# A change to a kernel

A Trainium2 kernel in Tile for eight cores. Each change is traced through the code before it is run; then its result is given, and at the end why.

## The inputs

From the reference program:

~~~python
kernel_name = 'mk_adaln_d1_jaxref_r8_f9248b'
_drawn_inputs = setup_float32
def setup_float32(seed: int=0):
    np.random.seed(seed)
    _w = jnp.asarray
    def _L0_attn_setup():
        import jax, jax.numpy as jnp
        import numpy as np
        D_MODEL, D_QKV, N_HEADS = (128, 64, 16)
        key = jax.random.key(0)
        k_x, k_qkv, k_out = jax.random.split(key, 3)
        X = jax.random.normal(k_x, (2, 256, D_MODEL), dtype=jnp.float32)
        W_qkv = jax.random.normal(k_qkv, (D_MODEL, 3 * D_QKV * N_HEADS), dtype=jnp.float32) * D_MODEL ** (-0.5)
        W_out = jax.random.normal(k_out, (D_QKV * N_HEADS, D_MODEL), dtype=jnp.float32) * (D_QKV * N_HEADS) ** (-0.5)
        return {'X': X, 'W_qkv': W_qkv, 'W_out': W_out}
    _L0_attn_in = _L0_attn_setup()
    def _L0_ffn_setup():
        import jax, jax.numpy as jnp
        import numpy as np
        E = 8
        TOP_K = 2
        DIM = 128
        HID = 256
        key = jax.random.key(0)
        k1, k2, k3, k4, k5 = jax.random.split(key, 5)
        s = 0.02
        x = jax.random.normal(k1, (2, 256, DIM), dtype=jnp.float32)
        Wg = jax.random.normal(k2, (DIM, E), dtype=jnp.float32) * s
        W1 = jax.random.normal(k3, (E, DIM, HID), dtype=jnp.float32) * s
        W2 = jax.random.normal(k4, (E, DIM, HID), dtype=jnp.float32) * s
        W3 = jax.random.normal(k5, (E, HID, DIM), dtype=jnp.float32) * s
        return {'x': x, 'Wg': Wg, 'W1': W1, 'W2': W2, 'W3': W3}
    _L0_ffn_in = _L0_ffn_setup()
    _L0_c = _w((lambda *s: np.random.randn(*s).astype(np.float32) * 0.05)(1, 128))
    _L0_wmod = _w((lambda *s: np.random.randn(*s).astype(np.float32) * 0.05)(128, 6 * 128) * 128 ** (-0.5))
    _d = {'L0_attn_X': _L0_attn_in['X'], 'L0_attn_W_qkv': _L0_attn_in['W_qkv'], 'L0_attn_W_out': _L0_attn_in['W_out'], 'L0_ffn_Wg': _L0_ffn_in['Wg'], 'L0_ffn_W1': _L0_ffn_in['W1'], 'L0_ffn_W2': _L0_ffn_in['W2'], 'L0_ffn_W3': _L0_ffn_in['W3'], 'L0_c': _L0_c, 'L0_wmod': _L0_wmod}
    _x0 = _d['L0_attn_X']
    _d['L0_attn_X'] = jax.random.normal(jax.random.fold_in(jax.random.key(0), 1), (1, 2048, 128), dtype=_x0.dtype)
    del _x0
    return _d
def setup_float32(seed=0):
    import zlib
    import numpy as np
    out = dict(_drawn_inputs(seed))
    spreads = {}
    factors = {'L0_ffn_Wg': 8.0, 'L0_ffn_W1': 8.0, 'L0_ffn_W2': 8.0, 'L0_ffn_W3': 8.0}
    for name, (base, spread) in spreads.items():
        noise = np.random.default_rng([zlib.crc32(name.encode()), seed]).standard_normal(out[name].shape)
        drawn = base * np.exp(spread * noise) if base else spread * noise
        out[name] = jnp.asarray(drawn.astype(out[name].dtype))
    for name, factor in factors.items():
        out[name] = (out[name] * factor).astype(out[name].dtype)
    return out
def setup_inputs():
    return {k: jnp.asarray(v).astype(jnp.bfloat16) for k, v in setup_float32(0).items()}
~~~

## The kernel

This version passes the check below. Parts that the changes do not touch are left out, as marked.

~~~python
import math
from concourse import mybir, bass
from concourse.kernels.custom_comms.mesh import tile_mesh_allgather_device, tile_mesh_alltoall_device
F32 = mybir.dt.float32
BF16 = mybir.dt.bfloat16
U32 = mybir.dt.uint32
AF = mybir.ActivationFunctionType
ALU = mybir.AluOpType
ET = mybir.EngineType
GROUPS = [list(range(8))]
NB = 4
RD_LO, RD_HI = math.exp(-60.0), math.exp(40.0)
T = 64
WARM = (27, 4, 3, 2)
TAIL_WARM = (22, 24, 14, 12)
def input_shard_spec():
    return {"L0_attn_W_qkv": (None, ("core_a", "core_b", "hbm"))}
def kernel(tc, ins, outs):
    nc = tc.nc
    x, wqkv, wout = ins["L0_attn_X"], ins["L0_attn_W_qkv"], ins["L0_attn_W_out"]
    wg, w1, w2, w3 = ins["L0_ffn_Wg"], ins["L0_ffn_W1"], ins["L0_ffn_W2"], ins["L0_ffn_W3"]
    c, wmod = ins["L0_c"], ins["L0_wmod"]
    out = outs[0]
    xv = x[:].rearrange("b (p t) d -> p (b t) d", t=16)
    xh = x[:].rearrange("b (h p t) d -> (b h) p t d", h=2, t=16)
    outv = out[:].rearrange("b (p t) d -> p (b t) d", t=16)
    with tc.sbuf_pool(name="cst", bufs=1) as cst, \
# ... lines 28 to 34 left out
        x_sb = cst.tile([128, 6, 128], BF16, name="x_sb")
        w_sb = cst.tile([128, 384], BF16, name="w_sb")
        c_col = cst.tile([128, 1], BF16, name="c_col")
        wm_sb = cst.tile([128, 768], BF16, name="wm_sb")
        wo_sb = cst.tile([128, 8, 128], BF16, name="wo_sb")
        wg_sb = cst.tile([128, 8], BF16, name="wg_sb")
        w1_sb = cst.tile([128, 8, 256], BF16, name="w1_sb")
        w2_sb = cst.tile([128, 8, 256], BF16, name="w2_sb")
        w3_sb = cst.tile([128, 16, 128], BF16, name="w3_sb")
        xo_sb = cst.tile([T, NB, 128], BF16, name="xo_sb")
        nc.scalar.dma_start(out=c_col[:], in_=c[:].rearrange("a p -> p a"))
        nc.sync.dma_start(out=x_sb[:, 0:2, :], in_=xv[:, 0:2, :])
        nc.scalar.dma_start(out=w_sb[:], in_=wqkv[:, :])
        nc.sync.dma_start(out=x_sb[:, 2:4, :], in_=xv[:, 2:4, :])
        nc.sync.dma_start(out=wm_sb[:, 0:256], in_=wmod[:, 0:256])
        pid = nc.sync.partition_id()
        nc.sync.dma_start(out=x_sb[:, 4:5, :], in_=xv[:, bass.ds(pid + 4, 1), :])
        nc.sync.dma_start(out=x_sb[0:64, 5:6, :],
                          in_=xh[bass.ds(pid % 2, 1), :, bass.ds(pid // 2 + 12, 1), :].rearrange("h p t d -> (h p) t d"))
        nc.sync.dma_start(out=wm_sb[:, 256:768], in_=wmod[:, 256:768])
        def late_loads(after):
            first = nc.sync.dma_start(out=wo_sb[:], in_=wout[:, :].rearrange("(r p) d -> p r d", p=128))
            tc.add_manual_dep(first.ins, after.ins.name, mybir.DependencyInfo(mybir.DependencyClass.Sync, mybir.DependencyReason.DATA),
                              reason="the exchange of the normalised tokens goes first")
            nc.sync.dma_start(out=w3_sb[:], in_=w3[:].rearrange("e (b p) d -> p (e b) d", p=128))
            nc.sync.dma_start(out=wg_sb[:], in_=wg[:, :])
            nc.sync.dma_start(out=w1_sb[:], in_=w1[:].rearrange("e d h -> d e h"))
            nc.sync.dma_start(out=w2_sb[:], in_=w2[:].rearrange("e d h -> d e h"))
            half, ti = pid // 4, pid % 4
            for b in range(NB):
                nc.sync.dma_start(out=xo_sb[:, b:b + 1, :],
                                  in_=xh[bass.ds(half, 1), :, bass.ds(ti + 4 * b, 1), :].rearrange("h p t d -> (h p) t d"))
        ident_f = cst.tile([128, 128], F32, name="ident_f")
        ident = cst.tile([128, 128], BF16, name="ident")
        epsc = cst.tile([128, 1], F32, name="epsc")
        mhalf = cst.tile([128, 4], F32, name="mhalf")
        iota8 = cst.tile([128, 8], F32, name="iota8")
        v_aug = cst.tile([128, 16, 2, 65], BF16, name="v_aug")
# ... lines 73 to 79 left out
        for e in range(8):
            nc.gpsimd.memset(iota8[:, e:e + 1], float(e))
        ones = cst.tile([T, 128], BF16, name="ones")
        nc.gpsimd.memset(ones[:], 1.0)
        onef = cst.tile([128, 1], F32, name="onef")
        nc.gpsimd.memset(onef[:], 1.0)
        warm = cst.tile([128, 128], BF16, name="warm")
        nc.vector.memset(warm[:], 0.0)
        qz = cst.tile([128, 2, 2048], BF16, name="qz")
        nc.vector.memset(qz[64:128, 0, :], 0.0)
        nc.vector.memset(qz[0:64, 1, 0:1024], 0.0)
        kT = cst.tile([128, 2048], BF16, name="kT")
        hT0 = cst.tile([128, 512], BF16, name="hT0")
        hTo = [cst.tile([128, n], BF16, name=f"hTo{n}") for n in (128, 64)]
        hTg = [cst.tile([128, 8, n], BF16, name=f"hTg{n}") for n in (128, 64)]
        hn = cst.tile([128, 6, 128], BF16, name="hn")
        st = cst.tile([128, 6, 6], F32, name="st")
        mv = cst.tile([128, 6, 2], F32, name="mv")
        rs = cst.tile([128, 6], F32, name="rs")
        ec = cst.tile([128, 1], F32, name="ec")
        sc = cst.tile([128, 1], BF16, name="sc")
        modc = cst.tile([128, 6], F32, name="modc")
        opc = cst.tile([128, 6], F32, name="opc")
        wq = cst.tile([128, 3, 128], BF16, name="wq")
        nmr = cst.tile([128, 1], F32, name="nmr")
        nc.gpsimd.tensor_copy(out=wq[:], in_=w_sb[:].rearrange("p (m t) -> p t m", t=3))
        def own(t):
            return slice(0, 64 if t == 5 else 128)
        def stats(t):
            nc.vector.bn_stats(out=st[own(t), t, :], in_=x_sb[own(t), t, :])
        def aggr(t):
            nc.vector.bn_aggr(out=mv[own(t), t, :], in_=st[own(t), t, :])
        def rstd(ts):
            nc.scalar.activation(out=rs[:, ts], in_=mv[:, ts, 1], func=AF.Ln, bias=epsc[:])
            nc.scalar.activation(out=rs[:, ts], in_=rs[:, ts], func=AF.Exp, scale=-0.5)
        def normalize(t, eng):
            eng.tensor_scalar(out=hn[own(t), t, :], in0=x_sb[own(t), t, :], scalar1=mv[own(t), t, 0:1], scalar2=rs[own(t), t:t + 1],
                              op0=ALU.subtract, op1=ALU.mult)
        def transposes(dst, ts, warm_after=0):
            ps_t = psm.tile([128, 512], BF16, name="ps_t", tag="m")
            cols = 0
            for t in ts:
                n = own(t).stop
                nc.tensor.transpose(out=ps_t[:, cols:cols + n], in_=hn[own(t), t, :], identity=ident[own(t), own(t)])
                cols += n
                keep_warm(warm_after)
            return lambda: nc.vector.tensor_scalar(out=dst, in0=ps_t[:, 0:cols], scalar1=opc[:, 1:2], scalar2=modc[:, 0:1],
                                                   op0=ALU.mult, op1=ALU.add)
        def hT(g, lo=0, hi=4):
            if g == 0:
                return hT0[:, 128 * lo:128 * hi]
            if g == 3:
                return hTg[1][:, 2 * lo:2 * hi, :].rearrange("p r t -> p (r t)")
            return hTg[0][:, 4 * (g - 1) + lo:4 * (g - 1) + hi, :].rearrange("p r t -> p (r t)")
        def proj(t, g, lo=0, hi=4, pool=psm, tag="m"):
            ps = pool.tile([128, 512], F32, name="ps_p", tag=tag)
            nc.tensor.matmul(out=ps[:, 128 * lo:128 * hi], lhsT=wq[:, t, :], rhs=hT(g, lo, hi), start=True, stop=True)
            return ps
        def proj_v(g):
            ps_v = psm.tile([128, 4, 128], F32, name="ps_v", tag="m")
            for i in range(4):
                nc.tensor.matmul(out=ps_v[:, i, :], lhsT=hT(g, i, i + 1), rhs=wq[:, 2, :], start=True, stop=True)
            nc.vector.tensor_copy(out=v_aug[:, 4 * g:4 * g + 4, :, 0:64], in_=ps_v[:].rearrange("p i (h d) -> p i h d", h=2))
        def q_evac(ps, g, lo, hi, copy):
            for h in range(2):
                r = slice(64 * h, 64 * h + 64)
                copy(qz[r, h, 512 * g + 128 * lo:512 * g + 128 * hi], ps[r, 128 * lo:128 * hi])
        ps_w = pss.tile([128, 2, 512], F32, name="ps_w", tag="s")
        def keep_warm(n):
            for _ in range(n):
                nc.tensor.matmul(out=ps_w[:, 0, 0:128], lhsT=warm[:], rhs=warm[:], start=True, stop=True)
        def k_evac(ps, g, cuts=(0, 512)):
            for lo, hi in zip(cuts, cuts[1:]):
                last = nc.vector.tensor_copy(out=kT[:, 512 * g + lo:512 * g + hi], in_=ps[:, lo:hi])
            return last
        nc.scalar.preload_act_table_set("natural_log_exp_and_others")
        nc.scalar.activation(out=ec[:], in_=c_col[:], func=AF.Exp, scale=-1.0)
        keep_warm(WARM[0])
        for t in (0, 1):
            stats(t)
        for t in (0, 1):
            aggr(t)
        rstd(slice(0, 2))
        nc.vector.tensor_scalar(out=ec[:], in0=ec[:], scalar1=1.0, scalar2=None, op0=ALU.add)
        nc.vector.reciprocal(out=ec[:], in_=ec[:])
        nc.vector.tensor_tensor(out=sc[:], in0=ec[:], in1=c_col[:], op=ALU.mult)
        for t in (2, 3):
            stats(t)
        for t in (2, 3):
            aggr(t)
        rstd(slice(2, 4))
        ps_mod = psm.tile([128, 512], F32, name="ps_mod", tag="m")
        for j in range(2):
            nc.tensor.matmul(out=ps_mod[:, j:j + 1], lhsT=wm_sb[:, j * 128:(j + 1) * 128], rhs=sc[:], start=True, stop=True)
        keep_warm(WARM[1])
        normalize(0, nc.vector)
        normalize(1, nc.vector)
        nc.vector.scalar_tensor_tensor(out=nmr[:], in0=mv[:, 3, 0:1], scalar=-1.0, in1=rs[:, 3:4], op0=ALU.mult, op1=ALU.mult)
        nc.vector.tensor_scalar(out=opc[:, 0:2], in0=ps_mod[:, 0:2], scalar1=1.0, scalar2=None, op0=ALU.add)
        nc.vector.tensor_copy(out=modc[:, 0:2], in_=ps_mod[:, 0:2])
        normalize(2, nc.gpsimd)
        nc.scalar.activation(out=hn[:, 3, :], in_=x_sb[:, 3, :], func=AF.Identity, scale=rs[:, 3:4], bias=nmr[:])
        evac_a = transposes(hT0[:, 0:256], (0, 1))
        evac_a()
        keep_warm(WARM[2])
        ps_q = proj(0, 0, 0, 2, pso, "o0")
        ps_k = proj(1, 0, 0, 2, pso, "o1")
        q_evac(ps_q, 0, 0, 2, lambda o, i: nc.scalar.activation(out=o, in_=i, func=AF.Copy))
        for t in (4, 5):
            stats(t)
        for t in (4, 5):
            aggr(t)
        nc.scalar.activation(out=rs[:, 4:5], in_=mv[:, 4:5, 1], func=AF.Ln, bias=epsc[:])
        nc.scalar.activation(out=rs[0:64, 5:6], in_=mv[0:64, 5:6, 1], func=AF.Ln, bias=epsc[0:64])
        nc.scalar.activation(out=rs[:, 4:5], in_=rs[:, 4:5], func=AF.Exp, scale=-0.5)
        nc.scalar.activation(out=rs[0:64, 5:6], in_=rs[0:64, 5:6], func=AF.Exp, scale=-0.5)
        nc.vector.tensor_copy(out=kT[:, 0:256], in_=ps_k[:, 0:256])
        evac_b = transposes(hT0[:, 256:512], (2, 3))
        evac_b()
        normalize(4, nc.vector)
        normalize(5, nc.vector)
        keep_warm(WARM[3])
        units = [(0, ((kt, i0, 2), (kt + 1, i0, 2))) for i0 in (0, 2) for kt in (0, 2)]
        units += [(0, ((kt, 0, 4),)) for kt in range(4, 16)]
        units += [(qb, ((kt, 0, 4),)) for qb in range(1, NB) for kt in range(16)]
        po, s_t, p_t = {}, {}, {}
        def emit_s(u):
            qb, pieces = units[u]
            s = pss.tile([128, 1024], F32, name="s", tag="s")
            s_t[u] = s
            o = 0
            for kt, i0, n in pieces:
                for h in range(2):
                    q0 = 512 * qb + 128 * i0
                    nc.tensor.matmul(out=s[:, o:o + 128 * n], lhsT=kT[:, kt * 128:(kt + 1) * 128],
                                     rhs=qz[:, h, q0:q0 + 128 * n], start=True, stop=True)
                    o += 128 * n
        def emit_exp(u):
            p = pp.tile([128, 1024], BF16, name="p", tag="p")
            p_t[u] = p
            nc.scalar.activation(out=p[:], in_=s_t.pop(u)[:], func=AF.Exp, scale=0.125)
        def emit_pv(u):
            qb, pieces = units[u]
            first = qb not in po
            if first:
                po[qb] = [pso.tile([128, 4, 65], F32, name=f"po{h}", tag=f"o{h}") for h in range(2)]
            p = p_t.pop(u)
            o = 0
            for j, (kt, i0, n) in enumerate(pieces):
                for h in range(2):
                    for i in range(n):
                        nc.tensor.matmul(out=po[qb][h][:, i0 + i, :], lhsT=p[:, o:o + 128], rhs=v_aug[:, kt, h, :],
                                         start=(first and j == 0 and i == 0), stop=(kt == 15), skip_group_check=True)
                        o += 128
        rd = cst.tile([128, NB, 2, 4], F32, name="rd")
        def norm_block(qb):
            att = wrk.tile([128, 4, 2, 64], BF16, name="att", tag="att")
            for h in range(2):
                nc.vector.reciprocal(out=rd[:, qb, h, :], in_=po[qb][h][:, :, 64])
            for h in range(2):
                nc.vector.tensor_tensor(out=att[:, :, h, :], in0=po[qb][h][:, :, 0:64],
                                        in1=rd[:, qb, h, :].unsqueeze(2).to_broadcast([128, 4, 64]), op=ALU.mult)
            return att
        recvs, fins = {}, {}
        def send_block(qb, att, sfx=""):
            ps_t = psm.tile([128, 512], BF16, name="ps_at", tag="m")
            for i in range(4):
                nc.tensor.transpose(out=ps_t[:, i * 128:(i + 1) * 128], in_=att[:, i, :, :].rearrange("p h d -> p (h d)"), identity=ident[:])
            attT = cst.tile([128, 8, T], BF16, name=f"attT{qb}{sfx}")
            nc.vector.tensor_copy(out=attT[:].rearrange("p (h i) t -> p i h t", h=2), in_=ps_t[:].rearrange("p (i h t) -> p i h t", i=4, h=2))
            recvs[qb] = cst.tile([128, 8, T], BF16, name=f"recv{qb}{sfx}")
            return attT
        def exchange(qb, attT):
            tile_mesh_alltoall_device(tc, recvs[qb][:], attT[:], replica_groups=GROUPS)
        def gather(qb, res, sfx=""):
            fins[qb] = cst.tile([T, 8, 128], BF16, name=f"fin{qb}{sfx}")
            tile_mesh_allgather_device(tc, fins[qb][:], res[:], "R p f -> S p R f", replica_groups=GROUPS)
        def ln2(qb):
            recv = recvs[qb]
            ps_o = psm.tile([128, 512], F32, name="ps_wo", tag="m")
            for r in range(8):
                nc.tensor.matmul(out=ps_o[0:T, 0:128], lhsT=recv[:, r, :], rhs=wo[:, r, :], start=(r == 0), stop=(r == 7))
            x2 = wrk.tile([T, 128], F32, name="x2", tag="x2")
            nc.vector.tensor_tensor(out=x2[:], in0=ps_o[0:T, 0:128], in1=xo_sb[:, qb, :], op=ALU.add)
            st2 = wrk.tile([T, 6], F32, name="st2", tag="st2")
            mv2 = wrk.tile([T, 2], F32, name="mv2", tag="mv2")
            rs2 = wrk.tile([T, 2], F32, name="rs2", tag="rs2")
            nc.vector.bn_stats(out=st2[:], in_=x2[:])
            nc.vector.bn_aggr(out=mv2[:], in_=st2[:])
            nc.vector.tensor_scalar(out=rs2[:, 0:1], in0=mv2[:, 1:2], scalar1=1e-5, scalar2=None, op0=ALU.add)
            nc.gpsimd.tensor_tensor(out=rs2[:, 1:2], in0=rs2[:, 0:1], in1=mhalf[0:T, 0:1], op=ALU.pow)
            h2 = wrk.tile([T, 128], F32, name="h2", tag="h2")
            nc.vector.tensor_scalar(out=h2[:], in0=x2[:], scalar1=mv2[:, 0:1], scalar2=rs2[:, 1:2], op0=ALU.subtract, op1=ALU.mult)
            return x2, h2
        def ffn_mm(ps, w, q, h2b):
            for e in range(4):
                for j in range(2):
                    nc.tensor.matmul(out=ps[:, e, j, :], lhsT=w[:, 4 * q + e, j * 128:(j + 1) * 128], rhs=h2b[:], start=True, stop=True)
        def top2(h2f):
            ps_l = psm.tile([128, 512], F32, name="ps_l", tag="m")
            nc.tensor.matmul(out=ps_l[0:T, 0:8], lhsT=h2f[:], rhs=wgf[:], start=True, stop=True)
            mx = wrk.tile([T, 8], F32, name="mx", tag="mx")
            ix = wrk.tile([T, 8], U32, name="ix", tag="ix")
            dd = wrk.tile([T, 2], F32, name="dd", tag="dd")
            oh = wrk.tile([T, 3, 8], F32, name="oh", tag="oh")
            lg = ps_l[0:T, 0:8]
            nc.vector.max(out=mx[:], in_=lg)
            nc.vector.tensor_tensor(out=dd[:, 0:1], in0=mx[:, 0:1], in1=mx[:, 1:2], op=ALU.subtract)
            nc.vector.max_index(out=ix[:], in_max=mx[:], in_values=lg)
            for j in range(2):
                nc.vector.tensor_scalar(out=oh[:, j, :], in0=iota8[0:T, :], scalar1=ix[:, j:j + 1], scalar2=None, op0=ALU.is_equal)
            nc.vector.tensor_tensor(out=oh[:, 2, :], in0=oh[:, 0, :], in1=oh[:, 1, :], op=ALU.subtract)
            return oh, dd
        def combine(oh, dd):
            cw = wrk.tile([T, 8], BF16, name="cw", tag="cw")
            dg = wrk.tile([T, T, 8], BF16, name="dg", tag="dg")
            nc.vector.scalar_tensor_tensor(out=cw[:], in0=oh[:, 2, :], scalar=dd[:, 1:2], in1=oh[:, 1, :], op0=ALU.mult, op1=ALU.add)
            nc.vector.tensor_tensor(out=dg[:], in0=id8[:], in1=cw[:].unsqueeze(1).to_broadcast([T, T, 8]), op=ALU.mult)
            return dg
        def spread(dg):
            ps_c = psm.tile([128, T, 8], F32, name="ps_c", tag="m")
            nc.tensor.matmul(out=ps_c[:].rearrange("p t e -> p (t e)"), lhsT=ones[:], rhs=dg[:].rearrange("p t e -> p (t e)"), start=True, stop=True)
            return ps_c
        def weigh(acts, ps_c, q):
            nc.vector.tensor_tensor(out=acts[:, 4 * q:4 * q + 4], in0=acts[:, 4 * q:4 * q + 4],
                                    in1=ps_c[:, :, 4 * q:4 * q + 4].rearrange("p t e -> p e t").unsqueeze(2).to_broadcast([128, 4, 2, T]), op=ALU.mult)
        def h2_tiles():
            return (wrk.tile([128, T], F32, name="h2f", tag="h2f"), wrk.tile([128, T], BF16, name="h2b", tag="h2b"),
                    wrk.tile([128, 8, 2, T], BF16, name="acts", tag="acts"))
        def post(qb, out, sfx=""):
            x2, h2 = ln2(qb)
            yield
            h2f, h2b, acts = h2_tiles()
            ps_h = psm.tile([128, 512], F32, name="ps_h", tag="m")
            nc.tensor.transpose(out=ps_h[:, 0:T], in_=h2[:], identity=ident_f[0:T, 0:T])
            nc.vector.tensor_scalar(out=h2f[:], in0=ps_h[:, 0:T], scalar1=opc[:, 4:5], scalar2=modc[:, 3:4], op0=ALU.mult, op1=ALU.add)
            nc.vector.tensor_copy(out=h2b[:], in_=h2f[:])
            yield
            oh, dd = top2(h2f)
            for q in range(2):
                ph = psm.tile([128, 4, 2, T], F32, name="ps_hh", tag="m")
                ffn_mm(ph, w1_sb, q, h2b)
                yield
                pg = psm.tile([128, 4, 2, T], F32, name="ps_gg", tag="m")
                ffn_mm(pg, w2_sb, q, h2b)
                yield
                eh = wrk.tile([128, 4, 2, T], F32, name="eh", tag="eh")
                hm = wrk.tile([128, 4, 2, T], BF16, name="hm", tag="hm")
                nc.scalar.activation(out=eh[:], in_=ph[:], func=AF.Exp, scale=-1.0)
                if q == 0:
                    nc.scalar.activation(out=dd[:, 1:2], in_=dd[:, 0:1], func=AF.Exp, scale=-1.0)
                    nc.vector.tensor_scalar(out=dd[:, 1:2], in0=dd[:, 1:2], scalar1=1.0, scalar2=None, op0=ALU.add)
                    nc.vector.reciprocal(out=dd[:, 1:2], in_=dd[:, 1:2])
                nc.vector.tensor_scalar(out=eh[:], in0=eh[:], scalar1=1.0, scalar2=None, op0=ALU.add)
                nc.vector.reciprocal(out=eh[:], in_=eh[:])
                nc.vector.tensor_tensor(out=hm[:], in0=eh[:], in1=ph[:], op=ALU.mult)
                nc.vector.tensor_tensor(out=acts[:, 4 * q:4 * q + 4], in0=pg[:], in1=hm[:], op=ALU.mult)
                if q == 0:
                    dg = combine(oh, dd)
                yield
            ps_c = spread(dg)
# ... lines 341 to 343 left out
            ps_y = psm.tile([128, 512], F32, name="ps_y", tag="m")
            for k in range(16):
                nc.tensor.matmul(out=ps_y[:, 0:T], lhsT=w3g[:, k, :], rhs=acts[:, k // 2, k % 2, :], start=(k == 0), stop=(k == 15))
            yT = wrk.tile([128, T], F32, name="yT", tag="yT")
            nc.vector.tensor_copy(out=yT[:], in_=ps_y[:, 0:T])
            yield
            ps_z = psm.tile([128, 512], F32, name="ps_z", tag="m")
            nc.tensor.transpose(out=ps_z[0:T, 0:128], in_=yT[:], identity=ident_f[:])
            res = wrk.tile([T, 128], BF16, name="res", tag="res")
            nc.vector.tensor_tensor(out=res[:], in0=ps_z[0:T, 0:128], in1=x2[:], op=ALU.add)
            out(qb, res, sfx)
        def post_tail(qb, flag_sum, flag_test):
            keep_warm(TAIL_WARM[0])
            x2, h2 = ln2(qb)
            keep_warm(TAIL_WARM[1])
            h2f, h2b, acts = h2_tiles()
            ps_h = psm.tile([128, 512], F32, name="ps_h", tag="m")
            nc.tensor.transpose(out=ps_h[:, 0:T], in_=h2[:], identity=ident_f[0:T, 0:T])
            ps_h2 = psm.tile([128, 512], F32, name="ps_h2", tag="m")
            nc.tensor.transpose(out=ps_h2[:, 0:T], in_=h2[:], identity=ident_f[0:T, 0:T])
            nc.vector.tensor_scalar(out=h2f[:], in0=ps_h[:, 0:T], scalar1=opc[:, 4:5], scalar2=modc[:, 3:4], op0=ALU.mult, op1=ALU.add)
            nc.scalar.activation(out=h2b[:], in_=ps_h2[:, 0:T], func=AF.Identity, scale=opc[:, 4:5], bias=modc[:, 3:4])
            oh, dd = top2(h2f)
            h0 = pso.tile([128, 4, 2, T], F32, name="h0", tag="o0")
            g0 = pso.tile([128, 4, 2, T], F32, name="g0", tag="o1")
            s_h1 = pss.tile([128, 2, 512], F32, name="s_h1", tag="s")
            h1 = s_h1[:, 0, :].rearrange("p (e j t) -> p e j t", e=4, j=2)
            g1 = psm.tile([128, 4, 2, T], F32, name="g1", tag="m")
            hh = wrk.tile([128, 8, 2, T], BF16, name="hh", tag="hh")
            cwb = wrk.tile([128, 8, T], BF16, name="cwb", tag="cwb")
            nc.scalar.activation(out=dd[:, 1:2], in_=dd[:, 0:1], func=AF.Tanh, scale=0.5)
            nc.vector.tensor_scalar(out=dd[:, 1:2], in0=dd[:, 1:2], scalar1=0.5, scalar2=0.5, op0=ALU.mult, op1=ALU.add)
            ffn_mm(h0, w1_sb, 0, h2b)
            nc.scalar.activation(out=hh[:, 0:4], in_=h0[:], func=AF.Silu)
            ffn_mm(h1, w1_sb, 1, h2b)
            nc.scalar.activation(out=hh[:, 4:8], in_=h1, func=AF.Silu)
            ffn_mm(g0, w2_sb, 0, h2b)
            ffn_mm(g1, w2_sb, 1, h2b)
            keep_warm(TAIL_WARM[2])
            dg = combine(oh, dd)
            ps_c = spread(dg)
            nc.scalar.activation(out=cwb[:].rearrange("p e t -> p t e"), in_=ps_c[:], func=AF.Copy)
# ... lines 386 to 393 left out
            ps_y = psm.tile([128, 512], F32, name="ps_y", tag="m")
            for k in range(16):
                nc.tensor.matmul(out=ps_y[0:T, 0:128], lhsT=acts[:, k // 2, k % 2, :], rhs=w3g[:, k, :], start=(k == 0), stop=(k == 15))
            res = wrk.tile([T, 128], BF16, name="res", tag="res")
            nc.vector.tensor_tensor(out=res[:], in0=ps_y[0:T, 0:128], in1=x2[:], op=ALU.add)
            return res
        def store(qb):
            nc.sync.dma_start(out=outv[:, 4 * qb:4 * qb + 4, :].rearrange("(h p) t d -> p h (t d)", h=2),
                              in_=fins[qb][:].rearrange("p (h t) d -> p h (t d)", h=2))
# ... lines 403 to 405 left out
        evac_o[0]()
        nc.vector.tensor_copy(out=kT[:, 256:512], in_=ps_k[:, 256:512])
        evac_o[1]()
        with tc.collective(replica_groups=GROUPS, shared_outs=[hTg[0][:], hTg[1][:]], sems=2) as cc:
            ns = [cc.remote_dma_broadcast_einops(hTg[i][:], hTo[i][:], remote_sem=cc.sems[i], repeat="R p f -> S p R f") for i in range(2)]
            for i in range(2):
                cc.wait_inc(cc.sems[i], ns[i], acquire=[hTg[i][:]])
        emit_s(1)
        ps_q = proj(0, 0, 2, 4, pso, "o0")
        q_evac(ps_q, 0, 2, 4, nc.vector.tensor_copy)
        proj_v(0)
        gab = cst.tile([128, 2, 128], F32, name="gab")
        wo = cst.tile([128, 8, 128], BF16, name="wo")
        w3g = cst.tile([128, 16, 128], BF16, name="w3g")
        wgf = cst.tile([128, 8], F32, name="wgf")
        id8 = cst.tile([T, T, 8], BF16, name="id8")
        def q_rest(g):
            ps = proj(0, g)
            q_evac(ps, g, 0, 4, nc.vector.tensor_copy)
        def gates():
            scb = cst.tile([128, 128], BF16, name="scb")
            gsg = cst.tile([128, 2, 128], F32, name="gsg")
            glo = cst.tile([128, 2, 128], F32, name="glo")
            nc.vector.tensor_copy(out=scb[:], in_=sc[:].to_broadcast([128, 128]))
            ps_g = psm.tile([128, 2, 128], F32, name="ps_g", tag="m")
            nc.tensor.matmul(out=ps_g[:, 0, :], lhsT=scb[:], rhs=wm_sb[:, 256:384], start=True, stop=True)
            nc.tensor.matmul(out=ps_g[:, 1, :], lhsT=scb[:], rhs=wm_sb[:, 640:768], start=True, stop=True)
            nc.vector.tensor_copy(out=gsg[:], in_=ps_g[:])
            nc.vector.tensor_scalar(out=gab[:], in0=gsg[:], scalar1=0.25, scalar2=None, op0=ALU.max)
            nc.vector.scalar_tensor_tensor(out=gab[:], in0=gsg[:], scalar=0.0, in1=gab[:], op0=ALU.is_ge, op1=ALU.mult)
            nc.vector.tensor_scalar(out=glo[:], in0=gsg[:], scalar1=-0.25, scalar2=None, op0=ALU.min)
            nc.vector.scalar_tensor_tensor(out=glo[:], in0=gsg[:], scalar=0.0, in1=glo[:], op0=ALU.is_lt, op1=ALU.mult)
            nc.vector.tensor_tensor(out=gab[:], in0=gab[:], in1=glo[:], op=ALU.add)
            nc.gpsimd.tensor_tensor(out=wo[:], in0=wo_sb[:], in1=gab[:, 0:1, :].to_broadcast([128, 8, 128]), op=ALU.mult)
            nc.gpsimd.tensor_tensor(out=w3g[:], in0=w3_sb[:], in1=gab[:, 1:2, :].to_broadcast([128, 16, 128]), op=ALU.mult)
            nc.vector.tensor_copy(out=id8[:], in_=ident[0:T, 0:T].unsqueeze(2).to_broadcast([T, T, 8]))
            nc.vector.memset(qz[0:64, 1, 1024:2048], 0.0)
            ps_mod = psm.tile([128, 512], F32, name="ps_mod", tag="m")
            for j in (3, 4):
                nc.tensor.matmul(out=ps_mod[:, j:j + 1], lhsT=wm_sb[:, j * 128:(j + 1) * 128], rhs=sc[:], start=True, stop=True)
            nc.vector.tensor_scalar(out=opc[:, 3:5], in0=ps_mod[:, 3:5], scalar1=1.0, scalar2=None, op0=ALU.add)
            nc.vector.tensor_copy(out=modc[:, 3:5], in_=ps_mod[:, 3:5])
            nc.vector.tensor_copy(out=wgf[:], in_=wg_sb[:])
        def project(g):
            k = k_evac(proj(1, g), g, (0, 128, 512))
            if g == 1:
                late_loads(k)
# ... lines 453 to 464 left out
        N = 16 * NB
# ... lines 466 to 468 left out
        def hold(qb, res, sfx):
            held.append(res)
        def step(b):
            if b not in posts:
                posts[b] = post(b, gather if b < NB - 2 else hold)
            next(posts[b], None)
# ... lines 475 to 495 left out
        ps_w = pss.tile([128, 2, 512], F32, name="ps_w2", tag="s")
        attT = send_block(last, atts[last])
        next(posts[last - 1], None)
        fins[last - 1] = cst.tile([T, 8, 128], BF16, name="fin_p")
        oks = cst.tile([128, 2, 32], F32, name="oks")
        cnt = cst.tile([128, 1], F32, name="cnt")
        cnts = cst.tile([128, 8, 1], F32, name="cnts")
# ... lines 503 to 515 left out
        tot = cst.tile([1, 1], F32, name="tot")
        bad = cst.tile([1, 1], mybir.dt.int32, name="bad")
        def flag_sum():
            ps_f = psm.tile([128, 512], F32, name="ps_f", tag="m")
            nc.tensor.matmul(out=ps_f[0:1, 0:8], lhsT=onef[:], rhs=cnts[:].rearrange("p r f -> p (r f)"), start=True, stop=True)
            return ps_f
        def flag_test(ps_f):
            nc.vector.tensor_reduce(out=tot[:], in_=ps_f[0:1, 0:8], axis=mybir.AxisListType.X, op=ALU.add)
            nc.vector.tensor_scalar(out=bad[:], in0=tot[:], scalar1=8 * 128 * 32 - 0.5, scalar2=None, op0=ALU.is_lt)
# ... lines 525 to 529 left out
        with tc.If(unsafe > 0, preferred_fallthrough_block=False):
            for qb in range(NB):
                att = wrk.tile([128, 4, 2, 64], BF16, name="att_m", tag="att")
                for i in range(4):
                    for h in range(2):
                        q0 = 512 * qb + 128 * i
                        ss = [pss.tile([128, 2, 512], F32, name="s_m", tag="s") for _ in range(2)]
                        mm = wrk.tile([128, 2], F32, name="mm", tag="mm")
                        nm = wrk.tile([128, 1], F32, name="nm", tag="nm")
                        pm = wrk.tile([128, 16, 128], BF16, name="pm", tag="pm")
                        pt = wrk.tile([128, 16, 128], BF16, name="pt", tag="pt")
                        for j in range(4):
                            nc.tensor.matmul(out=ss[j // 2][:, j % 2, :], lhsT=qz[64 * h:64 * h + 64, h, q0:q0 + 128],
                                             rhs=kT[64 * h:64 * h + 64, 512 * j:512 * j + 512], start=True, stop=True)
                        for j in range(2):
                            nc.vector.reduce_max(out=mm[:, j:j + 1], in_=ss[j][:].rearrange("p a b -> p (a b)"), axis=mybir.AxisListType.X)
                        nc.vector.tensor_tensor(out=nm[:], in0=mm[:, 0:1], in1=mm[:, 1:2], op=ALU.max)
                        nc.vector.tensor_scalar(out=nm[:], in0=nm[:], scalar1=-0.125, scalar2=None, op0=ALU.mult)
                        for j in range(2):
                            nc.scalar.activation(out=pm[:, 8 * j:8 * j + 8, :], in_=ss[j][:].rearrange("p a (c k) -> p (a c) k", k=128),
                                                 func=AF.Exp, scale=0.125, bias=nm[:])
                        for j in range(4):
                            ps_t = psm.tile([128, 4, 128], BF16, name="ps_pt", tag="m")
# ... lines 553 to 555 left out
                        pv = pso.tile([128, 512], F32, name="pv", tag="o0")
# ... lines 557 to 565 left out
~~~

## The check

Each version is built for the chip and then run in the instruction-level simulator with its race detector on. The run must end, and the outputs must be finite and agree with the reference within bounds. A version can fail by a data race, a semaphore race, a deadlock, NaN or inf, wrong values, a read of memory that it has not written, or a refusal by the build. The simulator fills memory that was never written with NaN and refuses most reads of bytes that still belong to an earlier tile. Tile gives a tile its slot at its first write; tiles of one tag take their slots in the order in which the code first writes them, while other ready work may be reordered; a deadlock over slots is found when the kernel is built. The race detector takes semaphore waits and drains, with what follows from them, as order. Queue order serves between TensorE's matmuls and transposes, except in the row-tile case below; on another engine it does not order a compute instruction's write after an earlier compute instruction's read, whatever the distance. It also counts as data races, when nothing orders them, two engines on one PSUM bank and 32-partition quadrant, reads included; two matmuls from different row tiles of one tiling mode into one bank and quadrant; and two Pool instructions in which different Q7 cores both read or both write the same 16 partitions, the cores being counted from each operand's start partition. A wait on an engine's compute instruction covers its earlier compute instructions. Most reads of SBUF or PSUM bytes last written under another tensor's name are refused, padding included.

## Change 1, to the kernel above

~~~diff
--- before.py
+++ after.py
@@ -11,7 +11,7 @@
 NB = 4
 RD_LO, RD_HI = math.exp(-60.0), math.exp(40.0)
 T = 64
-WARM = (27, 4, 3, 2)
+WARM = (30, 5, 4, 0)
 TAIL_WARM = (22, 24, 14, 12)
 def input_shard_spec():
     return {"L0_attn_W_qkv": (None, ("core_a", "core_b", "hbm"))}
@@ -43,10 +43,9 @@
         w3_sb = cst.tile([128, 16, 128], BF16, name="w3_sb")
         xo_sb = cst.tile([T, NB, 128], BF16, name="xo_sb")
         nc.scalar.dma_start(out=c_col[:], in_=c[:].rearrange("a p -> p a"))
-        nc.sync.dma_start(out=x_sb[:, 0:2, :], in_=xv[:, 0:2, :])
+        nc.sync.dma_start(out=x_sb[:, 0:4, :], in_=xv[:, 0:4, :])
+        nc.sync.dma_start(out=wm_sb[:, 0:256], in_=wmod[:, 0:256])
         nc.scalar.dma_start(out=w_sb[:], in_=wqkv[:, :])
-        nc.sync.dma_start(out=x_sb[:, 2:4, :], in_=xv[:, 2:4, :])
-        nc.sync.dma_start(out=wm_sb[:, 0:256], in_=wmod[:, 0:256])
         pid = nc.sync.partition_id()
         nc.sync.dma_start(out=x_sb[:, 4:5, :], in_=xv[:, bass.ds(pid + 4, 1), :])
         nc.sync.dma_start(out=x_sb[0:64, 5:6, :],
@@ -85,9 +84,7 @@
         nc.gpsimd.memset(onef[:], 1.0)
         warm = cst.tile([128, 128], BF16, name="warm")
         nc.vector.memset(warm[:], 0.0)
-        qz = cst.tile([128, 2, 2048], BF16, name="qz")
-        nc.vector.memset(qz[64:128, 0, :], 0.0)
-        nc.vector.memset(qz[0:64, 1, 0:1024], 0.0)
+        qT = cst.tile([128, 2048], BF16, name="qT")
         kT = cst.tile([128, 2048], BF16, name="kT")
         hT0 = cst.tile([128, 512], BF16, name="hT0")
         hTo = [cst.tile([128, n], BF16, name=f"hTo{n}") for n in (128, 64)]
@@ -103,6 +100,7 @@
         wq = cst.tile([128, 3, 128], BF16, name="wq")
         nmr = cst.tile([128, 1], F32, name="nmr")
         nc.gpsimd.tensor_copy(out=wq[:], in_=w_sb[:].rearrange("p (m t) -> p t m", t=3))
+        nc.gpsimd.memset(mv[64:128, 5, :], 1.0)
         def own(t):
             return slice(0, 64 if t == 5 else 128)
         def stats(t):
@@ -110,8 +108,8 @@
         def aggr(t):
             nc.vector.bn_aggr(out=mv[own(t), t, :], in_=st[own(t), t, :])
         def rstd(ts):
-            nc.scalar.activation(out=rs[:, ts], in_=mv[:, ts, 1], func=AF.Ln, bias=epsc[:])
-            nc.scalar.activation(out=rs[:, ts], in_=rs[:, ts], func=AF.Exp, scale=-0.5)
+            nc.vector.tensor_scalar(out=rs[:, ts], in0=mv[:, ts, 1], scalar1=1e-5, scalar2=None, op0=ALU.add)
+            nc.gpsimd.tensor_tensor(out=rs[:, ts], in0=rs[:, ts], in1=mhalf[:, 0:ts.stop - ts.start], op=ALU.pow)
         def normalize(t, eng):
             eng.tensor_scalar(out=hn[own(t), t, :], in0=x_sb[own(t), t, :], scalar1=mv[own(t), t, 0:1], scalar2=rs[own(t), t:t + 1],
                               op0=ALU.subtract, op1=ALU.mult)
@@ -140,10 +138,6 @@
             for i in range(4):
                 nc.tensor.matmul(out=ps_v[:, i, :], lhsT=hT(g, i, i + 1), rhs=wq[:, 2, :], start=True, stop=True)
             nc.vector.tensor_copy(out=v_aug[:, 4 * g:4 * g + 4, :, 0:64], in_=ps_v[:].rearrange("p i (h d) -> p i h d", h=2))
-        def q_evac(ps, g, lo, hi, copy):
-            for h in range(2):
-                r = slice(64 * h, 64 * h + 64)
-                copy(qz[r, h, 512 * g + 128 * lo:512 * g + 128 * hi], ps[r, 128 * lo:128 * hi])
         ps_w = pss.tile([128, 2, 512], F32, name="ps_w", tag="s")
         def keep_warm(n):
             for _ in range(n):
@@ -155,18 +149,20 @@
         nc.scalar.preload_act_table_set("natural_log_exp_and_others")
         nc.scalar.activation(out=ec[:], in_=c_col[:], func=AF.Exp, scale=-1.0)
         keep_warm(WARM[0])
-        for t in (0, 1):
-            stats(t)
-        for t in (0, 1):
-            aggr(t)
-        rstd(slice(0, 2))
+        stats(0)
+        stats(1)
+        aggr(0)
         nc.vector.tensor_scalar(out=ec[:], in0=ec[:], scalar1=1.0, scalar2=None, op0=ALU.add)
+        aggr(1)
+        nc.scalar.activation(out=rs[:, 0:2], in_=mv[:, 0:2, 1], func=AF.Ln, bias=epsc[:])
+        nc.scalar.activation(out=rs[:, 0:2], in_=rs[:, 0:2], func=AF.Exp, scale=-0.5)
+        nc.scalar.preload_act_table_set("exp_and_others")
+        stats(2)
         nc.vector.reciprocal(out=ec[:], in_=ec[:])
+        stats(3)
         nc.vector.tensor_tensor(out=sc[:], in0=ec[:], in1=c_col[:], op=ALU.mult)
-        for t in (2, 3):
-            stats(t)
-        for t in (2, 3):
-            aggr(t)
+        aggr(2)
+        aggr(3)
         rstd(slice(2, 4))
         ps_mod = psm.tile([128, 512], F32, name="ps_mod", tag="m")
         for j in range(2):
@@ -174,25 +170,22 @@
         keep_warm(WARM[1])
         normalize(0, nc.vector)
         normalize(1, nc.vector)
-        nc.vector.scalar_tensor_tensor(out=nmr[:], in0=mv[:, 3, 0:1], scalar=-1.0, in1=rs[:, 3:4], op0=ALU.mult, op1=ALU.mult)
         nc.vector.tensor_scalar(out=opc[:, 0:2], in0=ps_mod[:, 0:2], scalar1=1.0, scalar2=None, op0=ALU.add)
         nc.vector.tensor_copy(out=modc[:, 0:2], in_=ps_mod[:, 0:2])
-        normalize(2, nc.gpsimd)
-        nc.scalar.activation(out=hn[:, 3, :], in_=x_sb[:, 3, :], func=AF.Identity, scale=rs[:, 3:4], bias=nmr[:])
+        stats(4)
         evac_a = transposes(hT0[:, 0:256], (0, 1))
         evac_a()
         keep_warm(WARM[2])
         ps_q = proj(0, 0, 0, 2, pso, "o0")
         ps_k = proj(1, 0, 0, 2, pso, "o1")
-        q_evac(ps_q, 0, 0, 2, lambda o, i: nc.scalar.activation(out=o, in_=i, func=AF.Copy))
-        for t in (4, 5):
-            stats(t)
-        for t in (4, 5):
-            aggr(t)
-        nc.scalar.activation(out=rs[:, 4:5], in_=mv[:, 4:5, 1], func=AF.Ln, bias=epsc[:])
-        nc.scalar.activation(out=rs[0:64, 5:6], in_=mv[0:64, 5:6, 1], func=AF.Ln, bias=epsc[0:64])
-        nc.scalar.activation(out=rs[:, 4:5], in_=rs[:, 4:5], func=AF.Exp, scale=-0.5)
-        nc.scalar.activation(out=rs[0:64, 5:6], in_=rs[0:64, 5:6], func=AF.Exp, scale=-0.5)
+        nc.vector.scalar_tensor_tensor(out=nmr[:], in0=mv[:, 3, 0:1], scalar=-1.0, in1=rs[:, 3:4], op0=ALU.mult, op1=ALU.mult)
+        nc.scalar.activation(out=hn[:, 3, :], in_=x_sb[:, 3, :], func=AF.Identity, scale=rs[:, 3:4], bias=nmr[:])
+        nc.scalar.activation(out=qT[:, 0:256], in_=ps_q[:, 0:256], func=AF.Copy)
+        normalize(2, nc.vector)
+        stats(5)
+        aggr(4)
+        aggr(5)
+        rstd(slice(4, 6))
         nc.vector.tensor_copy(out=kT[:, 0:256], in_=ps_k[:, 0:256])
         evac_b = transposes(hT0[:, 256:512], (2, 3))
         evac_b()
@@ -211,8 +204,8 @@
             for kt, i0, n in pieces:
                 for h in range(2):
                     q0 = 512 * qb + 128 * i0
-                    nc.tensor.matmul(out=s[:, o:o + 128 * n], lhsT=kT[:, kt * 128:(kt + 1) * 128],
-                                     rhs=qz[:, h, q0:q0 + 128 * n], start=True, stop=True)
+                    nc.tensor.matmul(out=s[:, o:o + 128 * n], lhsT=kT[64 * h:64 * h + 64, kt * 128:(kt + 1) * 128],
+                                     rhs=qT[64 * h:64 * h + 64, q0:q0 + 128 * n], start=True, stop=True)
                     o += 128 * n
         def emit_exp(u):
             p = pp.tile([128, 1024], BF16, name="p", tag="p")
@@ -275,25 +268,26 @@
             for e in range(4):
                 for j in range(2):
                     nc.tensor.matmul(out=ps[:, e, j, :], lhsT=w[:, 4 * q + e, j * 128:(j + 1) * 128], rhs=h2b[:], start=True, stop=True)
-        def top2(h2f):
+        def top2(h2f, half):
             ps_l = psm.tile([128, 512], F32, name="ps_l", tag="m")
             nc.tensor.matmul(out=ps_l[0:T, 0:8], lhsT=h2f[:], rhs=wgf[:], start=True, stop=True)
             mx = wrk.tile([T, 8], F32, name="mx", tag="mx")
             ix = wrk.tile([T, 8], U32, name="ix", tag="ix")
             dd = wrk.tile([T, 2], F32, name="dd", tag="dd")
-            oh = wrk.tile([T, 3, 8], F32, name="oh", tag="oh")
+            oh = wrk.tile([T, 4, 8], F32, name="oh", tag="oh")
             lg = ps_l[0:T, 0:8]
             nc.vector.max(out=mx[:], in_=lg)
             nc.vector.tensor_tensor(out=dd[:, 0:1], in0=mx[:, 0:1], in1=mx[:, 1:2], op=ALU.subtract)
             nc.vector.max_index(out=ix[:], in_max=mx[:], in_values=lg)
             for j in range(2):
-                nc.vector.tensor_scalar(out=oh[:, j, :], in0=iota8[0:T, :], scalar1=ix[:, j:j + 1], scalar2=None, op0=ALU.is_equal)
+                nc.vector.tensor_scalar(out=oh[:, j, :], in0=iota8[0:T, :], scalar1=ix[:, j:j + 1], scalar2=half, op0=ALU.is_equal, op1=ALU.mult)
             nc.vector.tensor_tensor(out=oh[:, 2, :], in0=oh[:, 0, :], in1=oh[:, 1, :], op=ALU.subtract)
+            nc.vector.tensor_tensor(out=oh[:, 3, :], in0=oh[:, 0, :], in1=oh[:, 1, :], op=ALU.add)
             return oh, dd
-        def combine(oh, dd):
+        def combine(oh, dd, fill=None):
             cw = wrk.tile([T, 8], BF16, name="cw", tag="cw")
             dg = wrk.tile([T, T, 8], BF16, name="dg", tag="dg")
-            nc.vector.scalar_tensor_tensor(out=cw[:], in0=oh[:, 2, :], scalar=dd[:, 1:2], in1=oh[:, 1, :], op0=ALU.mult, op1=ALU.add)
+            nc.vector.scalar_tensor_tensor(out=cw[:], in0=oh[:, 2, :], scalar=dd[:, 1:2], in1=oh[:, 3, :], op0=ALU.mult, op1=ALU.add)
             nc.vector.tensor_tensor(out=dg[:], in0=id8[:], in1=cw[:].unsqueeze(1).to_broadcast([T, T, 8]), op=ALU.mult)
             return dg
         def spread(dg):
@@ -315,7 +309,7 @@
             nc.vector.tensor_scalar(out=h2f[:], in0=ps_h[:, 0:T], scalar1=opc[:, 4:5], scalar2=modc[:, 3:4], op0=ALU.mult, op1=ALU.add)
             nc.vector.tensor_copy(out=h2b[:], in_=h2f[:])
             yield
-            oh, dd = top2(h2f)
+            oh, dd = top2(h2f, 0.25)
             for q in range(2):
                 ph = psm.tile([128, 4, 2, T], F32, name="ps_hh", tag="m")
                 ffn_mm(ph, w1_sb, q, h2b)
@@ -323,16 +317,12 @@
                 pg = psm.tile([128, 4, 2, T], F32, name="ps_gg", tag="m")
                 ffn_mm(pg, w2_sb, q, h2b)
                 yield
-                eh = wrk.tile([128, 4, 2, T], F32, name="eh", tag="eh")
+                th = wrk.tile([128, 4, 2, T], BF16, name="th", tag="th")
                 hm = wrk.tile([128, 4, 2, T], BF16, name="hm", tag="hm")
-                nc.scalar.activation(out=eh[:], in_=ph[:], func=AF.Exp, scale=-1.0)
+                nc.scalar.activation(out=th[:], in_=ph[:], func=AF.Tanh, scale=0.5)
                 if q == 0:
-                    nc.scalar.activation(out=dd[:, 1:2], in_=dd[:, 0:1], func=AF.Exp, scale=-1.0)
-                    nc.vector.tensor_scalar(out=dd[:, 1:2], in0=dd[:, 1:2], scalar1=1.0, scalar2=None, op0=ALU.add)
-                    nc.vector.reciprocal(out=dd[:, 1:2], in_=dd[:, 1:2])
-                nc.vector.tensor_scalar(out=eh[:], in0=eh[:], scalar1=1.0, scalar2=None, op0=ALU.add)
-                nc.vector.reciprocal(out=eh[:], in_=eh[:])
-                nc.vector.tensor_tensor(out=hm[:], in0=eh[:], in1=ph[:], op=ALU.mult)
+                    nc.scalar.activation(out=dd[:, 1:2], in_=dd[:, 0:1], func=AF.Tanh, scale=0.5)
+                nc.vector.scalar_tensor_tensor(out=hm[:], in0=th[:], scalar=1.0, in1=ph[:], op0=ALU.add, op1=ALU.mult)
                 nc.vector.tensor_tensor(out=acts[:, 4 * q:4 * q + 4], in0=pg[:], in1=hm[:], op=ALU.mult)
                 if q == 0:
                     dg = combine(oh, dd)
@@ -363,7 +353,7 @@
             nc.tensor.transpose(out=ps_h2[:, 0:T], in_=h2[:], identity=ident_f[0:T, 0:T])
             nc.vector.tensor_scalar(out=h2f[:], in0=ps_h[:, 0:T], scalar1=opc[:, 4:5], scalar2=modc[:, 3:4], op0=ALU.mult, op1=ALU.add)
             nc.scalar.activation(out=h2b[:], in_=ps_h2[:, 0:T], func=AF.Identity, scale=opc[:, 4:5], bias=modc[:, 3:4])
-            oh, dd = top2(h2f)
+            oh, dd = top2(h2f, 0.5)
             h0 = pso.tile([128, 4, 2, T], F32, name="h0", tag="o0")
             g0 = pso.tile([128, 4, 2, T], F32, name="g0", tag="o1")
             s_h1 = pss.tile([128, 2, 512], F32, name="s_h1", tag="s")
@@ -372,7 +362,6 @@
             hh = wrk.tile([128, 8, 2, T], BF16, name="hh", tag="hh")
             cwb = wrk.tile([128, 8, T], BF16, name="cwb", tag="cwb")
             nc.scalar.activation(out=dd[:, 1:2], in_=dd[:, 0:1], func=AF.Tanh, scale=0.5)
-            nc.vector.tensor_scalar(out=dd[:, 1:2], in0=dd[:, 1:2], scalar1=0.5, scalar2=0.5, op0=ALU.mult, op1=ALU.add)
             ffn_mm(h0, w1_sb, 0, h2b)
             nc.scalar.activation(out=hh[:, 0:4], in_=h0[:], func=AF.Silu)
             ffn_mm(h1, w1_sb, 1, h2b)
@@ -412,7 +401,7 @@
                 cc.wait_inc(cc.sems[i], ns[i], acquire=[hTg[i][:]])
         emit_s(1)
         ps_q = proj(0, 0, 2, 4, pso, "o0")
-        q_evac(ps_q, 0, 2, 4, nc.vector.tensor_copy)
+        nc.vector.tensor_copy(out=qT[:, 256:512], in_=ps_q[:, 256:512])
         proj_v(0)
         gab = cst.tile([128, 2, 128], F32, name="gab")
         wo = cst.tile([128, 8, 128], BF16, name="wo")
@@ -421,7 +410,7 @@
         id8 = cst.tile([T, T, 8], BF16, name="id8")
         def q_rest(g):
             ps = proj(0, g)
-            q_evac(ps, g, 0, 4, nc.vector.tensor_copy)
+            nc.vector.tensor_copy(out=qT[:, 512 * g:512 * g + 512], in_=ps[:])
         def gates():
             scb = cst.tile([128, 128], BF16, name="scb")
             gsg = cst.tile([128, 2, 128], F32, name="gsg")
@@ -439,7 +428,6 @@
             nc.gpsimd.tensor_tensor(out=wo[:], in0=wo_sb[:], in1=gab[:, 0:1, :].to_broadcast([128, 8, 128]), op=ALU.mult)
             nc.gpsimd.tensor_tensor(out=w3g[:], in0=w3_sb[:], in1=gab[:, 1:2, :].to_broadcast([128, 16, 128]), op=ALU.mult)
             nc.vector.tensor_copy(out=id8[:], in_=ident[0:T, 0:T].unsqueeze(2).to_broadcast([T, T, 8]))
-            nc.vector.memset(qz[0:64, 1, 1024:2048], 0.0)
             ps_mod = psm.tile([128, 512], F32, name="ps_mod", tag="m")
             for j in (3, 4):
                 nc.tensor.matmul(out=ps_mod[:, j:j + 1], lhsT=wm_sb[:, j * 128:(j + 1) * 128], rhs=sc[:], start=True, stop=True)
@@ -539,7 +527,7 @@
                         pm = wrk.tile([128, 16, 128], BF16, name="pm", tag="pm")
                         pt = wrk.tile([128, 16, 128], BF16, name="pt", tag="pt")
                         for j in range(4):
-                            nc.tensor.matmul(out=ss[j // 2][:, j % 2, :], lhsT=qz[64 * h:64 * h + 64, h, q0:q0 + 128],
+                            nc.tensor.matmul(out=ss[j // 2][:, j % 2, :], lhsT=qT[64 * h:64 * h + 64, q0:q0 + 128],
                                              rhs=kT[64 * h:64 * h + 64, 512 * j:512 * j + 512], start=True, stop=True)
                         for j in range(2):
                             nc.vector.reduce_max(out=mm[:, j:j + 1], in_=ss[j][:].rearrange("p a b -> p (a b)"), axis=mybir.AxisListType.X)
~~~

### Trace

1. The hunks, in the diff's order.
- `WARM` becomes (30, 5, 4, 0). This sets counts of dummy matmuls into `ps_w`, tag "s".
- Loads: `x_sb[:, 0:4, :]` in one DMA; the `wm_sb[:, 0:256]` load follows it.
- `qz` [128, 2, 2048] and two of its memsets go; `qT` [128, 2048] BF16 comes.
- A Pool memset of `mv[64:128, 5, :]` is added.
- `rstd` moves from ScalarE Ln/Exp to a VectorE add and a Pool pow with `mhalf`.
- `q_evac` is removed.
- The opening statistics are reordered, Ln/Exp is kept for `rs[:, 0:2]`, and a preload of "exp_and_others" is added.
- The middle section is reordered: `normalize(2, nc.vector)`, a whole-width copy into `qT[:, 0:256]`, and `rstd(slice(4, 6))`.
- `emit_s` uses 64-partition slices of `kT` and `qT`, with output columns of tile `s` (tag "s") as before.
- `top2` gains `half`; `oh` grows to [T, 4, 8]. `combine` uses `oh[:, 3, :]`.
- `post` gets `th` (BF16) and Tanh instead of `eh`; `post_tail` drops one affine on `dd`.
- `qT[:, 256:512]`, `q_rest` and the `qz` operand in the fallback block are converted; the third `qz` memset goes.

2. `WARM`: `keep_warm(0)` runs no matmul. The others rewrite `ps_w[:, 0, 0:128]` with `start=True` and K = 128, all from one row tile. This closes.

3. Loads: `x_sb[:, 0:4, :]` covers exactly the union of the two earlier DMAs (tiles 0 to 3). The source slice `xv[:, 0:4, :]` has the same shape. Every reader depends on the one DMA.

4. Are the bytes of `qT` all written before they are read? Columns 0:256 come from `nc.scalar.activation(out=qT[:, 0:256], in_=ps_q[:, 0:256], func=AF.Copy)`. Columns 256:512 come from the VectorE copy after `emit_s(1)`, and columns 512g to 512g+511 from `q_rest(g)`. `units[1]` is `(0, ((2, 0, 2), (3, 0, 2)))`: it reads q columns 0:256 and `kT` columns 256:512. `kT[:, 256:512]` is copied between `evac_o[0]()` and `evac_o[1]()`, before `emit_s(1)`. The calls of `q_rest` lie in lines left out. On the printed lines this closes.

5. `mv` and `rstd`: `rstd(slice(4, 6))` reads `mv[:, 4:6, 1]` on 128 partitions, but `aggr(5)` writes only partitions 0:64 of tile 5. Is the upper half unwritten? `nc.gpsimd.memset(mv[64:128, 5, :], 1.0)` fills it under the same name, so the add gives about 1.00001 and the pow stays finite. `mhalf` is [128, 4] and the slice is 2 wide. Its fill is in a left-out line, but `ln2` uses the same tile as the exponent of the same rstd. All Pool operands lie in SBUF. The in-place pow starts at partition 0 for its inputs and output. No printed Pool instruction except the memset writes `mv`. This closes.

6. Activation tables: Ln on `rs[:, 0:2]` comes before the preload of "exp_and_others". The Trainium skill lists tanh and exp in that set, so the Exp calls of `emit_exp` and the Tanh calls of `post` find their functions. The remaining Ln calls are gone from the printed lines.

7. `nmr`, `hn[:, 3, :]` and `normalize(2, nc.vector)` read `rs[:, 2:4]`, which `rstd(slice(2, 4))` writes earlier in the code. `stats(4)` and `stats(5)` come before `aggr(4)` and `aggr(5)`. These close.

8. `emit_s` now gives TensorE two row tiles: h = 0 reads partitions 0:64 of `kT` and `qT`, h = 1 reads 64:128. The contraction of 64 rows gives the score of one head, as the zero-padded 128 rows did, so the arithmetic is equal. The placement needs the output columns by hand. The tile is `s = pss.tile([128, 1024], F32)`, 4096 bytes per partition, so two banks of 2 KiB: columns 0:512 and 512:1024.
- Last and middle units, such as `(1, ((7, 0, 4),))`: n = 4, h = 0 writes 0:512 (first bank) and h = 1 writes 512:1024 (second bank). The row tiles use different banks.
- Units 0 to 3 have two pieces with n = 2. Unit 1, piece (2, 0, 2): h = 0 writes 0:256 with o = 0; `o += 128 * n` gives 256; h = 1 writes 256:512. Piece (3, 0, 2): h = 0 writes 512:768, h = 1 writes 768:1024.

9. Do the two matmuls of piece (2, 0, 2) share a bank and quadrant? Each has 128 stationary columns, so each writes all 128 partitions, hence all four quadrants. Columns 0:256 are bytes 0 to 1023 and columns 256:512 are bytes 1024 to 2047, the same 2 KiB bank. The first runs on the row tile at row 0, the second on the row tile at row 64, both in 64-row mode. The same holds for the second piece in the other bank.

10. Does anything order them? They stand next to each other in the inner `for h in range(2)` loop, on one engine, on disjoint columns. Both need the same `kT` and `qT` copies, and no wait on the first matmul's completion lies between them. Queue order serves between TensorE's matmuls and transposes, but not across row tiles of one tiling mode in one bank and quadrant, and Tile leaves such a pair to queue order. The Trainium skill's PSUM page says that two TensorE writes from different row tiles of one tiling mode into one bank and quadrant raise the collision error, at 4 or more fp32 columns per matmul; here there are 256. Disjoint columns do not help, since the guard is by bank and quadrant. In the version before, both matmuls had K = 128 and therefore one row tile. The call `emit_s(1)` is printed at top level, so the pair does run. This is a data race.

11. Remaining places, FFN in `post`: `hm = (th + 1) * ph`, with `th = tanh(ph / 2)`, is twice silu. The gate is `0.25 * ((oh0 - oh1) * tanh(d / 2) + oh0 + oh1)`, half of the two sigmoid weights, so the product is right. In `post_tail` Silu is exact and `half` is 0.5, which matches the dropped affine. `hm` has one PSUM input (`ph`), which is legal on VectorE. `oh[:, 3, :]` is written in `top2` before `combine` reads it.

12. Fallback block: `qT[64 * h:64 * h + 64, q0:q0 + 128]` against the same partitions of `kT`. Within one h all four matmuls are one row tile, and each writes its own bank of `ss`. Across h the tiles take new slots of tag "s" after their readers. No new conflict shows. Space falls: `qT` is 4 KiB per partition against 8 KiB for `qz`, and `th` is BF16 where `eh` was F32.

13. Weighing: values, written bytes and operand legality close on the printed lines. The left-out parts hold no line that could separate two adjacent matmuls within `emit_s`. The fault met first, and on every schedule, is the pair of row tiles in one bank in the two-piece units. The forecast is a data race reported at the first half-width score unit.

Verdict before the run: it fails with a data race (chance of passing: 4 in 100).

### Result

The version failed with a data race.

~~~text
concourse.bass_interp.WorkerRaceCondition: Worker process crashed during simulation: 1 (exit code 1), 2 (exit code 1), 3 (exit code 1), 5 (exit code 1), 6 (exit code 1), 7 (exit code 1), 8 (exit code 1)
Worker 1 raised bass_rust.PsumBankConflict: PSUM bank conflict (core 0): PE WRITE(s_274) and the earlier PE WRITE(s_274) both use PSUM bank 2, partitions 0-31, and nothing orders them: the earlier instruction is PE instruction #96 and engine PE is only synchronized with PE instructions through #90. PSUM collision: two Tensor Engine matmuls from different row tiles (stationary operands at SBUF partitions 0 and 64, tiling mode 64x128) write the same PSUM bank quadrant (partitions 0-127 and 0-127) without ordering. The PE array runs different row tiles of one tiling mode concurrently; on trn2 thi [cut]
Prior Instruction I-275 :  PE Matmult wait:S[Activation_88]>=5 out=[dt.float32@s_274_set:[[1024, 128], [1, 256]]] in=[dt.bfloat16@qT_164_set:[[2048, 64], [1, 256]], dt.bfloat16@kT_165_set:[[2048, 64], [1, 128]]] start_tensor_calc=True stop_tensor_calc=True tile_size=(64, 128) tile_position=(0, 0) ldweights=False  layer=timed_kernel
Current Instruction I-276 :  PE Matmult out=[dt.float32@s_274_set+256:[[1024, 128], [1, 256]]] in=[dt.bfloat16@qT_164_set+131072:[[2048, 64], [1, 256]], dt.bfloat16@kT_165_set+131072:[[2048, 64], [1, 128]]] start_tensor_calc=True stop_tensor_calc=True tile_size=(64, 128) tile_position=(64, 0) ldweights=False  layer=timed_kernel
Prior Instruction Traceback:
File "kernel.py", line 392, in kernel
emit_s(0)
File "kernel.py", line 207, in emit_s
nc.tensor.matmul(out=s[:, o:o + 128 * n], lhsT=kT[64 * h:64 * h + 64, kt * 128:(kt + 1) * 128],
~~~

## Why change 1 failed

Another version passed the same check. Against the failing version:

~~~diff
--- before.py
+++ after.py
@@ -200,13 +200,11 @@
             qb, pieces = units[u]
             s = pss.tile([128, 1024], F32, name="s", tag="s")
             s_t[u] = s
-            o = 0
-            for kt, i0, n in pieces:
+            for j, (kt, i0, n) in enumerate(pieces):
                 for h in range(2):
-                    q0 = 512 * qb + 128 * i0
+                    o, q0 = 512 * h + 128 * n * j, 512 * qb + 128 * i0
                     nc.tensor.matmul(out=s[:, o:o + 128 * n], lhsT=kT[64 * h:64 * h + 64, kt * 128:(kt + 1) * 128],
                                      rhs=qT[64 * h:64 * h + 64, q0:q0 + 128 * n], start=True, stop=True)
-                    o += 128 * n
         def emit_exp(u):
             p = pp.tile([128, 1024], BF16, name="p", tag="p")
             p_t[u] = p
@@ -217,13 +215,12 @@
             if first:
                 po[qb] = [pso.tile([128, 4, 65], F32, name=f"po{h}", tag=f"o{h}") for h in range(2)]
             p = p_t.pop(u)
-            o = 0
             for j, (kt, i0, n) in enumerate(pieces):
                 for h in range(2):
                     for i in range(n):
+                        o = 512 * h + 128 * (n * j + i)
                         nc.tensor.matmul(out=po[qb][h][:, i0 + i, :], lhsT=p[:, o:o + 128], rhs=v_aug[:, kt, h, :],
                                          start=(first and j == 0 and i == 0), stop=(kt == 15), skip_group_check=True)
-                        o += 128
         rd = cst.tile([128, NB, 2, 4], F32, name="rd")
         def norm_block(qb):
             att = wrk.tile([128, 4, 2, 64], BF16, name="att", tag="att")
~~~

The change drops the zero-padded `qz`. `lhsT=kT[64 * h:64 * h + 64, ...]` with `rhs=qT[64 * h:64 * h + 64, ...]` makes each head a 64-row matmul, and the message shows `tile_size=(64, 128)` at positions (0, 0) and (64, 0). The offset loop stayed: in unit 0, piece (0, 0, 2), `o` is 0 for h = 0 and `o += 128 * n` makes it 256 for h = 1. Columns 0:256 and 256:512 of F32 are bytes 0 to 1023 and 1024 to 2047, one 2 KiB bank, on all 128 partitions. I-275 and I-276 are that pair; PE is synchronized only through #90, while the earlier write is #96.

The deciding rule stands in the check's text, the message and a skill page: queue order does not cover different row tiles of one tiling mode in one bank and quadrant. Earlier, K = 128 gave both heads one row tile.

The repair's `o = 512 * h + 128 * n * j` in `emit_s` gives each head its own bank; `o = 512 * h + 128 * (n * j + i)` in `emit_pv` reads `p` in the same layout. This cures the fault. A chip would be harmed too (not run): the PSUM page records error 1004 at 4 or more fp32 columns per matmul, and here there are 256.

The trace in hindsight. Steps 8 to 10 decided it: two row tiles, 256 fp32 columns each, in one bank, with only queue order between them. The trace worked the pair out on `emit_s(1)`, while the message names `emit_s(0)`, whose call is not printed; unit 0 has the same offsets, and step 13's first half-width unit fits it. The result confirms the bank conflict and the missing order. The passing version keeps the rest of the change. Step 4 rested on left-out calls of `q_rest`, step 5 on the unprinted fill of `mhalf`, and step 12 on unprinted buffer counts for tag "s".

To carry over. When zero-padded full-height matmuls become 64-row slices, recompute each output's bank for every piece width, since outputs of different row tiles of one tiling mode must not share a PSUM bank and quadrant without a wait or an explicit drain. Check the half-width units, not only the full-width ones.
